# A change to a kernel

A Trainium2 kernel in raw Bass. Each change is traced through the code before it is run; then its result is given, and at the end why.

## The inputs

The reference program's inputs, by name, type and shape:

~~~text
x: float32 [4, 512, 256]
ctx_1024: float32 [4, 1601, 256]
L0_attn_Wq: float32 [256, 1024]
L0_attn_Wk: float32 [256, 1024]
L0_attn_Wv: float32 [256, 1024]
L0_attn_Wo: float32 [1024, 256]
L0_attn_bo: float32 [256]
L0_attn_rel_pos_bias: float32 [16, 256]
L0_xattn_Wq: float32 [256, 256]
L0_xattn_bq: float32 [256]
L0_xattn_Wkv: float32 [512, 256]
L0_xattn_bkv: float32 [512]
L0_xattn_q_gamma: float32 [16]
L0_xattn_k_gamma: float32 [16]
L0_ffn_classifier_weight: float32 [40, 256]
L0_ffn_e_score_correction_bias: float32 [40]
L0_ffn_gate_up_proj: float32 [40, 256, 256]
L0_ffn_down_proj: float32 [32, 256, 128]
~~~

## The kernel

This version passes the check below. Parts that the changes do not touch are left out, as marked.

~~~python
import math
from collections import namedtuple
from contextlib import ExitStack
import concourse.bass as bass
from concourse import mybir
F32 = mybir.dt.float32
F32R = mybir.dt.float32r
I32 = mybir.dt.int32
ALU = mybir.AluOpType
ACT = mybir.ActivationFunctionType
AX = mybir.AxisListType
P = 128
B, T, D = 4, 512, 256
KD = D // P
TT = T // P
H = 16
# ... lines 17 to 22 left out
XD = D // H
E_ROUTED, E_ALL, TOP_K, INTER = 32, 40, 6, 128
ROUTE_SCALE = 2.5
TILES = B * TT
LN_EPS = 1e-5
RMS_EPS = 1.1920928955078125e-07
RSQRT_MAGIC = 0x5F3759DF
REGION = B * T
N_TILES = TILES * TOP_K + E_ROUTED
IDLE = 1 + E_ROUTED * REGION
TRASH = IDLE + P
# ... lines 34 to 40 stand in the diff
    def then_wait(self, ins):
        self.n += 1
        ins.then_inc(self.sem, 1)
        self.eng.wait_ge(self.sem, self.n)
def rsqrt(dve, chain, out, x, tmp, done=None):
    chain.then_wait(dve.tensor_scalar(out.bitcast(I32), x.bitcast(I32), -0.5, float(RSQRT_MAGIC),
                                      ALU.mult, ALU.add))
    for step in range(3):
        chain.then_wait(dve.scalar_tensor_tensor(out=tmp, in0=out, scalar=-0.5, in1=out,
                                                 op0=ALU.mult, op1=ALU.mult))
        chain.then_wait(dve.tensor_tensor(tmp, tmp, x, ALU.mult))
        last = dve.scalar_tensor_tensor(out=out, in0=tmp, scalar=1.5, in1=out,
                                        op0=ALU.add, op1=ALU.mult)
        if step == 2 and done is not None:
            last.then_inc(done, 1)
        else:
            chain.then_wait(last)
def layernorm(dve, chain, out, x, tiles, stats, mean_var, var, rstd, tmp, done=None):
    for t in range(tiles):
        last = dve.bn_stats(stats[:, t, :], x[:, t, :])
    chain.then_wait(last)
    for t in range(tiles):
        last = dve.bn_aggr(mean_var[:, t, :], stats[:, t, :])
    chain.then_wait(last)
    chain.then_wait(dve.tensor_scalar(var, mean_var[:, 0:tiles, 1], LN_EPS, None, ALU.add))
    rsqrt(dve, chain, rstd, var, tmp)
    for t in range(tiles):
        last = dve.tensor_scalar(out[:, t, :], x[:, t, :], mean_var[:, t, 0:1], rstd[:, t:t + 1],
                                 ALU.subtract, ALU.mult)
        if done is not None and t % TT == TT - 1:
            last.then_inc(done, 1)
    return last
def self_attention(nc, held, x, wq, wk, wv, wo, bo, bias_rev, ext_scratch, x1, rows, parts):
    STEPS = PAIRS * TT
    LAG_T = 2
    LAG_PV = 4
    SLOTS = 6
# ... lines 78 to 81 left out
    LOAD_X_AT = 15
# ... lines 83 to 88 left out
    LAST = STEPS * B + LOAD_X_AT + 1
# ... lines 90 to 110 left out
    with ExitStack() as ctx:
        def sb(name, shape, dt=F32):
            return ctx.enter_context(nc.sbuf_tensor("sa_" + name, shape, dt))
        def bank(name):
            return ctx.enter_context(nc.psum_tensor("sa_" + name, [P, 512], F32))
        def sem(name):
            return held.enter_context(nc.semaphore("sa_" + name))
        ident = sb("ident", [P, P])
# ... lines 119 to 123 left out
        x_sb = sb("x", [P, TT, D])
# ... lines 125 to 135 left out
        stats = sb("stats", [P, TT, 6])
        mean_var = sb("mean_var", [P, TT, 2])
        var = sb("var", [P, TT])
        rstd = sb("rstd", [P, TT])
        tmp = sb("tmp", [P, TT])
# ... lines 141 to 162 left out
        xn_ready = sem("xn_ready")
# ... lines 164 to 180 left out
        filled = sem("filled")
# ... lines 182 to 184 left out
        def wait_out(eng, f):
            if act_out[f]:
                eng.wait_ge(fill_out_act, act_out[f])
            if dve_out[f]:
                eng.wait_ge(fill_out, dve_out[f])
# ... lines 190 to 531 left out
def cross_attention(nc, held, finished, psum_left, x1, ctx_t, wq_t, bq, wkv_t, bkv, q_gamma, k_gamma, x2, cls_t, score_bias, rows,
# ... lines 533 to 535 left out
    QUADS = H // 4
    KT = -(-M_KEYS // P)
    GROUPS = [(0, 4), (4, 8), (8, 12), (12, KT)]
    KB_OF = [0, 1, 0, 2]
    SLOTS = QUADS * KT
    LAG_PV = 2
# ... lines 542 to 545 left out
    SPAN_AT = [0, 400, 800, M_KEYS - SPAN]
# ... lines 547 to 565 left out
    LOAD_X_AT = 15
    STORE_AT = 6
    NORM_X_AT = 44
    O_AT = 4
    PRO_BANKS = [6, 7, 0, 1, 2, 3, 4, 5]
# ... lines 571 to 577 stand in the diff
    ROUTE_LOAD_AT = {(B - 2, 30): 0, (B - 2, 32): 1, (B - 1, 16): 2}
    ROUTE_NORM_AT = {(B - 2, 38): 0, (B - 1, 1): 1, (B - 1, 17): 2}
# ... lines 580 to 585 left out
    HUGE = 3.0e38
# ... lines 587 to 604 left out
    act_out, dve_out, prepared, before = {}, {}, {}, {}
    n_act = n_dve = 0
    for b in range(-1, B + 1):
        for s in slots_of(b):
            group = (b * SLOTS + s - LAG_PV) // KT
# ... lines 610 to 627 left out
    with ExitStack() as ctx:
        def sb(name, shape, dt=F32):
            return ctx.enter_context(nc.sbuf_tensor("xa_" + name, shape, dt))
        def sem(name):
            return held.enter_context(nc.semaphore("xa_" + name))
# ... lines 633 to 635 left out
        x_sb = sb("x", [P, TT, D])
# ... lines 637 to 647 left out
        ident = sb("ident", [P, P])
        ones = sb("ones", [P, P], F32R)
        stats = sb("stats", [P, TT, 6])
        mean_var = sb("mean_var", [P, TT, 2])
        var = sb("var", [P, TT])
        rstd = sb("rstd", [P, TT])
        tmp = sb("tmp", [P, TT])
# ... lines 655 to 671 left out
        o_norm = sb("o_norm", [P, TT, 4, XD])
# ... lines 673 to 680 left out
        packed = packed_area.rearrange("p (t w) -> p t w", w=ROW)
        meta = packed[:, :, D:].rearrange("p t (a k) -> p t a k", k=TOP_K)
# ... lines 683 to 691 left out
        picks, weights, choice = by_expert(raw[0][:], 0), by_expert(raw[0][:], 160), with_sentinels(raw[0][:], 320)
        place, left = by_expert(raw[1][:], 0), with_sentinels(raw[1][:], 160)
        ones_r, earlier_r, mask = piece(ct_hi[0][:], 0, P), piece(ct_hi[0][:], P, P), by_expert(ct_hi[0][:], 2 * P)
        counted = [piece(ct_hi[1][:], i * 200, 200) for i in range(2)]
        at = ROUTED * TT * ROW
        cls = piece(k_area[:], at, KD * E_ALL).rearrange("p (c e) -> p c e", c=KD)
        bias_row = piece(k_area[:], at + 80, E_ALL)
# ... lines 699 to 705 left out
        zero_w = sb("zero_w", [P, TT])
        banks = ctx.enter_context(nc.psum_tensor("xa_banks", [P, 8, 512], F32))
# ... lines 708 to 713 left out
        const_ready = sem("const_ready")
# ... lines 715 to 719 left out
        xn_ready = sem("xn_ready")
# ... lines 721 to 744 left out
        x2_part = sem("x2_part")
# ... lines 746 to 748 left out
        router_in = sem("router_in")
# ... lines 750 to 754 left out
        mask_ready = sem("mask_ready")
        row_ready = sem("row_ready")
# ... lines 757 to 762 left out
        def wait_out(eng, f):
            if act_out[f]:
                eng.wait_ge(prep_out_act, act_out[f])
            if dve_out[f]:
                eng.wait_ge(prep_out, dve_out[f])
# ... lines 768 to 828 left out
        def run_gpsimd(pool, more_consts):
# ... lines 830 to 898 left out
            def send(n):
# ... lines 900 to 902 left out
                pool.indirect_dma_start(
                    out=rows, out_offset=bass.IndirectOffsetOnAxis(ap=place_i[:, t, k:k + 1], axis=0),
                    in_=packed[:, t, :], in_offset=None).then_inc(sent[0], 16)
            pool.wait_ge(wkv_in, 16)
            chain.then_wait(pool.memset(ident[:], 0.0))
            chain.then_wait(pool.memset(xt[:, 0, 0:P], 0.0))
            pool.affine_select(out=ident[:], in_=ident[:], compare_op=ALU.not_equal, fill=1.0,
                               base=0, pattern=[[-1, P]], channel_multiplier=1
                               ).then_inc(const_ready, 1)
            pool.wait_ge(const_ready, 1)
            for j in range(4):
                chain.then_wait(pool.memset(xt[ROWS * j:ROWS * j + 1, 0, 0:P], 1.0))
            pool.tensor_copy(ones[:], xt[:, 0, 0:P]).then_inc(const_ready, 1)
            finished(pool)
            for v in v_one:
                last = pool.memset(v[:, :, :, XD:XD + 1], 1.0)
            last.then_inc(const_ready, 1)
            sends = 0
            for b in range(-1, B + 1):
                nb = b + 1
                for s in slots_of(b):
# ... lines 924 to 929 stand in the diff
                        cols = x_sb[:, :, (g % QUADS) * 4 * XD:(g % QUADS + 1) * 4 * XD]
                        pool.tensor_tensor(cols, cols, o_norm[:].rearrange("p t j d -> p t (j d)"),
                                           ALU.add).then_inc(x2_part, 1)
                    if 0 <= b < B and s == STORE_AT:
                        pool.wait_ge(x_in, 16 * (b + 1))
                        pool.tensor_tensor(x_sb[:], x_sb[:],
# ... lines 936 to 1263 left out
        def run_vector(dve):
# ... lines 1265 to 1368 left out
            def evacuate(b, s):
# ... lines 1370 to 1419 left out
                else:
                    group = (b * SLOTS + s) // KT - 1
                    heads = banks[:, bank, :].rearrange("p (t j d) -> p t j d", t=TT, j=4)
                    chain.then_wait(dve.reciprocal(rec[:], heads[:, :, :, XD:XD + 1]
                                                   .rearrange("p t j d -> p t (j d)")))
                    if group >= 1:
                        dve.wait_ge(x2_part, group)
# ... lines 1427 to 1432 stand in the diff
                          ).then_inc(xn_ready, 1)
            def shift(b):
                for n in range(2 * H * TT):
                    h, t, half = n // (2 * TT), n // 2 % TT, n % 2
                    dve.wait_ge(max_psum, 2 * H * TT * b + n + 1)
                    dve.tensor_reduce(maxima[:, h, t, half:half + 1],
                                      banks[:, 2 * (n % 2):2 * (n % 2) + 2, 0:SPAN],
                                      AX.XY, ALU.max).then_inc(max_ready, 1)
# ... lines 1441 to 1476 left out
            for b in range(-1, B + 1):
# ... lines 1478 to 1483 left out
                for s in slots_of(b):
# ... lines 1485 to 1488 left out
                    if j >= 0 and j % KT == KT - 1:
                        group = j // KT
# ... lines 1491 to 1511 left out
                    if s == GAIN_Q_AT:
                        dve.tensor_tensor(q_heads, q_heads, gain[:].unsqueeze(1)
                                          .to_broadcast([P, TT * H, XD]), ALU.mult
                                          ).then_inc(q_ready, 1)
                    if s == NORM_X_AT and nb + 1 < B:
                        normalise_x(nb + 1)
        def through(eng):
# ... lines 1519 to 1532 stand in the diff
    H_RING = 3
    W_RING = 3
    Y_RING = 16
    SCATTERS = 8
    SUM_LOADS = 8
    EARLY = 40
# ... lines 1539 to 1545 stand in the diff
    with ExitStack() as ctx:
        def sb(name, shape, dt=F32):
            return ctx.enter_context(nc.sbuf_tensor("mo_" + name, shape, dt))
        def skip(name, n=None):
            sb("skip_" + name, [P, (SKIPS[name] if n is None else n) // 4])
        def sem(name):
            return held.enter_context(nc.semaphore("mo_" + name))
        scores = sb("scores", [P, TT, E_ALL])
        ident = sb("ident", [P, P])
        ones = sb("ones", [P, P])
        ones_r = sb("ones_r", [P, P], F32R)
        earlier = sb("earlier", [P, P])
        earlier_r = sb("earlier_r", [P, P], F32R)
        numbers = sb("numbers", [P, E_ROUTED * TILES], I32)
        region_at = sb("region_at", [P, E_ALL])
        trash_at = sb("trash_at", [P, TT, TOP_K])
# ... lines 1562 to 1568 stand in the diff
        same = sb("same", [P, TT, TOP_K, E_ALL])
        choice = sb("choice", [P, TT, E_ALL + SENTINELS])
# ... lines 1571 to 1577 stand in the diff
        place_i = sb("place_i", [P, TT, TOP_K], I32)
        zero_w = sb("zero_w", [P, TT])
        stats = sb("stats", [P, TT, 6])
        mean_var = sb("mean_var", [P, TT, 2])
# ... lines 1582 to 1603 stand in the diff
        dest = sb("dest", [P, N_TILES], I32)
        skip("end_rows", 64)
        w_all = sb("w_all", [P, E_ROUTED * (KD * 2 * INTER + D)])
        DOWN_AT = E_ROUTED * KD * 2 * INTER
        acc = sb("acc", [P, TT * LAST, D])
        xs_t = [sb(f"xs_t{i}", [P, KD, P]) for i in range(T_RING)]
        silu = [sb(f"silu{i}", [P, P]) for i in range(2)]
        gu = [sb(f"gu{i}", [P, KD * 2 * INTER]) for i in range(W_RING)]
        hidden_t = [sb(f"hidden_t{i}", [P, P]) for i in range(H_RING)]
        y = [sb(f"y{i}", [P, D]) for i in range(Y_RING)]
# ... lines 1614 to 1633 stand in the diff
        diag_ready = sem("diag_ready")
        diag_psum = sem("diag_psum")
        steer_ready = sem("steer_ready")
# ... lines 1637 to 1643 left out
        y_psum = sem("y_psum")
        own_ready = sem("own_ready")
# ... lines 1646 to 1652 stand in the diff
        meta = packed[:, :, D:].rearrange("p t (a k) -> p t a k", k=TOP_K)
        def tokens(t):
            return own_x[:, t - TT * LAST, :] if t >= TT * LAST else acc[:, t, :]
        def load_weights(sp, lo, hi):
            at, n = lo * KD * 2 * INTER, (hi - lo) * KD * 2 * INTER
            sp.dma_start(w_all[:, at:at + n], gate_up_p[:, at:at + n]).then_inc(w_in, 16)
# ... lines 1659 to 1661 left out
        def parts_landed(eng, t):
            eng.wait_ge(parts_in[t % SUM_LOADS], 16 * (t // SUM_LOADS + 1))
        def tile_landed(eng, t):
            eng.wait_ge(y_sent[t % SCATTERS], 16 * (t // SCATTERS + 1))
        def run_sync(sp):
            kept.through(sp)
            load_weights(sp, FIRST_WEIGHTS, E_ROUTED)
            for i in range(2):
                at = i * E_ROUTED // 2 * D
                sp.dma_start(w_all[:, DOWN_AT + at:DOWN_AT + at + E_ROUTED // 2 * D],
                             down_p[:, at:at + E_ROUTED // 2 * D]).then_inc(w_in, 16)
            kept.stored(sp)
            sp.wait_ge(sent[0], 16 * SENT_BEFORE)
            sp.wait_ge(steer_ready, 1)
# ... lines 1676 to 1682 stand in the diff
                    sp.wait_ge(own_ready, t - X_RING + 1)
                at = sp.value_load(steer[0:1, t:t + 1], min_val=1, max_val=IDLE)
                sp.dma_start(xs[:, t % X_RING, :], rows[bass.ds(at, P), :]).then_inc(xs_in[t % X_RING], 16)
            for i in range(SCATTERS):
                sp.wait_ge(y_sent[i], 16 * (N_TILES // SCATTERS))
            for t in range(TILES):
                at = SPARE + t * P * TOP_K
# ... lines 1690 to 1695 left out
            for b in range(B):
                sp.wait_ge(out_ready, 1 + max(SUM_ORDER.index(t) for t in range(TT * (b + 1))))
                sp.dma_start(out_v[:, TT * b:TT * (b + 1), :],
                             own_x[:] if b == LAST else acc[:, TT * b:TT * (b + 1), :]).then_inc(out_done, 16)
            sp.wait_ge(out_done, 16 * B)
        def more_consts(pool):
# ... lines 1702 to 1710 left out
            chain.then_wait(pool.memset(ident[:], 0.0))
            chain.then_wait(pool.affine_select(out=ident[:], in_=ident[:], compare_op=ALU.not_equal,
                                               fill=1.0, base=0, pattern=[[-1, P]], channel_multiplier=1))
            pool.memset(ones[:], 1.0).then_inc(const_ready, 1)
            pool.wait_ge(const_ready, 1)
            chain.then_wait(pool.tensor_copy(ones_r[:], ones[:]))
            chain.then_wait(pool.affine_select(out=earlier[:], in_=ones[:], compare_op=ALU.is_gt, fill=0.0,
                                               base=0, pattern=[[1, P]], channel_multiplier=-1))
            chain.then_wait(pool.tensor_copy(earlier_r[:], earlier[:]))
            chain.then_wait(pool.memset(region_at[:, E_ROUTED:], FAR))
            numbered(region_at[:, 0:E_ROUTED], [[REGION, E_ROUTED]], 1, 0)
            numbered(trash_at[:], [[P * TOP_K, TT], [P, TOP_K]], TRASH + TT * LAST * TOP_K * P, 1)
# ... lines 1723 to 1729 stand in the diff
            pool.wait_ge(own_ready, t + 1)
            pool.wait_ge(y_ready, t + 1)
            pool.indirect_dma_start(
# ... lines 1733 to 1738 stand in the diff
                pool.indirect_dma_start(
                    out=rows, out_offset=bass.IndirectOffsetOnAxis(ap=place_i[:, t, k:k + 1], axis=0),
                    in_=packed[:, t, :], in_offset=None).then_inc(sent[1], 16)
                if n >= ALONE:
                    send_tile(pool, n - ALONE)
            for t in range(TT * TOP_K - ALONE, N_TILES):
                send_tile(pool, t)
        def run_tensor(pe):
            def keep_busy(n):
# ... lines 1748 to 1760 stand in the diff
                    last = pe.matmul(banks[:, 4, t * E_ALL:(t + 1) * E_ALL], xt[:, c, t * P:(t + 1) * P],
# ... lines 1762 to 1780 stand in the diff
                pe.wait_ge(xs_in[t % X_RING], 16 * (t // X_RING + 1))
                if t >= 2:
                    pe.wait_ge(t_out, t - 1)
                for c in range(KD):
                    last = pe.transpose(banks[:, t % 2, c * P:(c + 1) * P],
                                        xs[:, t % X_RING, c * P:(c + 1) * P], ident[:])
                last.then_inc(t_psum, 1)
            def front(t):
# ... lines 1789 to 1792 left out
                for half in range(2):
                    for c in range(KD):
                        at = c * 2 * INTER + half * INTER
# ... lines 1796 to 1818 left out
            for n, t in enumerate(SUMS_PE):
# ... lines 1820 to 1822 left out
                for k in range(TOP_K):
                    at = (t * TOP_K + k) * D
                    last = pe.matmul(banks[:, n % 2, 0:D], ident[:], w_all[:, at:at + D],
# ... lines 1826 to 1836 stand in the diff
                    act.wait_ge(gu_psum, t - T_RING + 1)
                act.activation(xs_t[t % T_RING][:].rearrange("p c n -> p (c n)"), banks[:, t % 2, 0:KD * P],
                               ACT.Copy).then_inc(t_out, 1)
            def copy_weights(t):
                e = act.value_load(steer[0:1, N_TILES + t:N_TILES + t + 1], min_val=0, max_val=E_ROUTED - 1)
# ... lines 1842 to 1845 left out
            act.wait_ge(steer_ready, 1)
# ... lines 1847 to 1850 left out
            for t in range(N_TILES):
# ... lines 1852 to 1856 left out
                    act.wait_ge(h_ready, t - 1)
# ... lines 1858 to 1883 stand in the diff
            for t in range(TT):
                last = dve.max(top[:, t, :], choice[:, t, :])
            chain.then_wait(last)
# ... lines 1887 to 1952 stand in the diff
                                              .to_broadcast([P, TT, E_ALL]), ALU.add))
            chain.then_wait(dve.tensor_tensor(place[:], place[:], mask[:].bitcast(F32), ALU.mult))
# ... lines 1955 to 1957 left out
            chain.then_wait(dve.tensor_tensor(
                same[:], place[:].unsqueeze(2).to_broadcast([P, TT, TOP_K, E_ALL]),
                six[:, :, 0:TOP_K].unsqueeze(3).to_broadcast([P, TT, TOP_K, E_ALL]), ALU.is_equal))
            chain.then_wait(dve.tensor_tensor(
                same[:], same[:], weights[:].unsqueeze(2).to_broadcast([P, TT, TOP_K, E_ALL]), ALU.mult))
# ... lines 1963 to 1974 stand in the diff
                    dve.wait_ge(xs_in[n % X_RING], 16 * (n // X_RING + 1))
                chain.then_wait(dve.tensor_tensor(hit[:], xs[:, i:i + 2, D:D + TOP_K],
                                                  row_no[:, t:t + 2].unsqueeze(2).to_broadcast([P, 2, TOP_K]),
# ... lines 1978 to 1981 left out
                chain.then_wait(dve.tensor_reduce(own[:, t:t + 2, :], hits[:], AX.X, ALU.add))
# ... lines 1983 to 1996 left out
            for t in range(N_TILES):
# ... lines 1998 to 2000 left out
                if t >= 2:
# ... lines 2002 to 2009 stand in the diff
                    dve.wait_ge(sum_psum, n + 1)
                    dve.tensor_tensor(tokens(t), banks[:, n % 2, 0:D], tokens(t), ALU.add
                                      ).then_inc(out_ready, 1)
                    continue
# ... lines 2014 to 2020 left out
def decoder_layer(nc, x, ctx_t, wq, wk, wv, wo, bo, bias_rev, xwq_t, xbq, xwkv_t, xbkv, q_gamma,
# ... lines 2022 to 2024 left out
    x2 = nc.dram_tensor("x2", (B, T, D), F32).ap()
    rows = nc.dram_tensor("rows", (TRASH + TILES * TOP_K * P, ROW), F32).ap()
    parts = nc.dram_tensor("parts", (SPARE + B * T * TOP_K, D), F32).ap()
    with nc.sbuf_tensor("picked", [P, E_ALL], F32R) as picked, nc.semaphore("sent0") as sent0, \
            nc.semaphore("sent1") as sent1:
        layers(nc, x, wq, wk, wv, wo, bo, bias_rev, ext_scratch, x1, rows, parts, ctx_t, xwq_t, xbq, xwkv_t,
               xbkv, q_gamma, k_gamma, x2, cls_t, score_bias, picked, (sent0, sent1), gate_up_p, down_p, out)
def layers(nc, x, wq, wk, wv, wo, bo, bias_rev, ext_scratch, x1, rows, parts, ctx_t, xwq_t, xbq, xwkv_t,
           xbkv, q_gamma, k_gamma, x2, cls_t, score_bias, picked, sent, gate_up_p, down_p, out):
    with ExitStack() as held:
        own, weights_used, finished, psum_left = self_attention(
            nc, held, x, wq, wk, wv, wo, bo, bias_rev, ext_scratch, x1, rows, parts)
        cross, first_loads, first_halves, first_norm, kept = cross_attention(
# ... lines 2038 to 2103 left out
~~~

## The check

Each version is built for the chip and then run in the instruction-level simulator with its race detector on. The run must end, and the outputs must be finite and agree with the reference within bounds. A version can fail by a data race, a semaphore race, a deadlock, NaN or inf, wrong values, a read of memory that it has not written, or a refusal by the build. The simulator fills memory that was never written with NaN and refuses most reads of bytes that still belong to an earlier tile.

## Change 1, to the kernel above

~~~diff
--- before.py
+++ after.py
@@ -34,7 +34,7 @@
 SPARE = N_TILES * P
 ROW = D + 3 * TOP_K
 Programs = namedtuple("Programs", "sync gpsimd tensor scalar vector")
-Kept = namedtuple("Kept", "x_sb cls bias_row router_in through stored")
+Kept = namedtuple("Kept", "x_sb cls bias_row router_in through stored sent_ready")
 class Chain:
     def __init__(self, eng, sem):
         self.eng, self.sem, self.n = eng, sem, 0
@@ -571,7 +571,7 @@
     ROUTED = B - 1
     ROUTE = {(B - 2, 42): ("rx", 0, 0), (B - 2, 44): ("rx", 0, 1), (B - 2, 45): ("rl", 0, 0),
              (B - 2, 51): ("rk", 0, 0), (B - 1, 6): ("rx", 1, 0), (B - 1, 7): ("rx", 1, 1),
-             (B - 1, 10): ("rl", 1, 0), (B - 1, 15): ("rk", 1, 0), (B - 1, 22): ("rx", 2, 0),
+             (B - 1, 10): ("rl", 1, 0), (B - 1, 19): ("rk", 1, 0), (B - 1, 22): ("rx", 2, 0),
              (B - 1, 23): ("rx", 2, 1), (B - 1, 26): ("rl", 2, 0), (B - 1, 32): ("rk", 2, 0)}
     ROUTE_CONSTS_AT = (B - 2, 36)
     ROUTE_LOADS_AT = (B - 2, 30)
@@ -924,6 +924,8 @@
                     step = step_of(b, s)
                     if step is not None and step[0] == "o":
                         g = (b * SLOTS + s) // KT - 1
+                        if g == QUADS * B - 1:
+                            continue
                         if g % QUADS == 0:
                             pool.wait_ge(x_bv_ready, g // QUADS + 1)
                         wait_out(pool, fill_at[b, s])
@@ -1427,6 +1429,11 @@
                     dve.tensor_tensor(o_norm[:], heads[:, :, :, 0:XD],
                                       rec[:].unsqueeze(3).to_broadcast([P, TT, 4, XD]), ALU.mult
                                       ).then_inc(prep_out, 1)
+                    if group == QUADS * B - 1:
+                        wait_out(dve, f)
+                        cols = x_sb[:, :, (QUADS - 1) * 4 * XD:]
+                        dve.tensor_tensor(cols, cols, o_norm[:].rearrange("p t j d -> p t (j d)"), ALU.add
+                                          ).then_inc(x2_part, 1)
             def normalise_x(batch):
                 dve.wait_ge(x_norm_in, 16 * (batch + 1))
                 layernorm(dve, chain, xn, xn, TT, stats, mean_var, var[:], rstd[:], tmp[:]
@@ -1519,14 +1526,16 @@
             eng.wait_ge(x2_part, QUADS * B)
         def stored(eng):
             eng.wait_ge(xr_out, 16 * ROUTED)
+        def sent_ready(eng):
+            eng.wait_ge(row_ready, ROUTED)
         return (Programs(run_sync, run_gpsimd, run_tensor, run_scalar, run_vector), first_loads, first_halves,
-                first_norm, Kept(x_sb, cls, bias_row, router_in, through, stored))
+                first_norm, Kept(x_sb, cls, bias_row, router_in, through, stored, sent_ready))
 def experts(nc, held, kept, sent, x2, gate_up_p, down_p, rows, parts, picked, out):
     SENTINELS = 2
     LAST = B - 1
     HUGE = 3.0e38
     FAR = 1.0e6
-    TO_WHOLE = 1.5 * 2 ** 23
+    TO_TILES = 1.5 * 2 ** 23 * P
     ZEROS = 16
     X_RING = 6
     T_RING = 3
@@ -1539,7 +1548,9 @@
     AHEAD = 2
     SENT_BEFORE = LAST * TT * TOP_K
     ALONE = 12
+    TOKENS_AT = {56: 0, 72: 1, 88: 2}
     FIRST_WEIGHTS = 22
+    EARLY_STEPS = 24
     SKIPS = {"x": 4096, "to_send": 288 + 14 * D * 4}
     SUMS_PE = [t for t in range(TILES - 1) if t % 3 == 1]
     SUM_ORDER = sorted(range(TILES), key=lambda t: t + 2.5 if t in SUMS_PE else t)
@@ -1562,7 +1573,11 @@
         spare_no = sb("spare_no", [P, TT, TOP_K])
         tile_no = sb("tile_no", [P, 1])
         spare_at = sb("spare_at", [P, N_TILES])
-        skip("end_consts", 2560)
+        is_late = sb("is_late", [P, 1])
+        late_rows = sb("late_rows", [P, 1])
+        caps = sb("caps", [P, 2])
+        first_row = sb("first_row", [P, 2])
+        skip("end_consts", 2432)
         skip("x")
         packed = sb("packed", [P, TT, ROW])
         xt = sb("xt", [P, KD, T])
@@ -1571,7 +1586,7 @@
         left = sb("left", [P, TT, E_ALL + SENTINELS])
         top = sb("top", [P, TT, 8])
         mask = sb("mask", [P, TT, E_ALL], F32R)
-        counted = sb("counted", [P, TT + 1, E_ALL], F32R)
+        counted = sb("counted", [P, TT, E_ALL], F32R)
         weights = sb("weights", [P, TT, E_ALL])
         place = sb("place", [P, TT, E_ALL])
         six = sb("six", [P, TT, 8])
@@ -1582,22 +1597,26 @@
         var = sb("var", [P, TT])
         rstd = sb("rstd", [P, TT])
         tmp = sb("tmp", [P, TT])
-        counts = sb("counts", [P, 2, E_ROUTED])
-        padded = [sb(f"padded{i}", [P, 2, ZEROS + E_ROUTED]) for i in range(3)]
-        is_early = sb("is_early", [P, 1])
-        is_late = sb("is_late", [P, 1])
-        slot_no = sb("slot_no", [P, 1])
+        counts = sb("counts", [P, E_ROUTED])
+        early_n = [sb(f"early_n{i}", [P, ZEROS + E_ROUTED]) for i in range(3)]
+        all_n = [sb(f"all_n{i}", [P, ZEROS + E_ROUTED]) for i in range(3)]
         taken = sb("taken", [P, E_ROUTED])
-        ends = sb("ends", [P, 2, E_ROUTED])
-        steps = sb("steps", [P, 2, E_ROUTED])
+        swap = sb("swap", [P, E_ROUTED])
+        early_ends = sb("early_ends", [P, E_ROUTED])
+        early_steps = sb("early_steps", [P, E_ROUTED])
+        ends = sb("ends", [P, E_ROUTED])
+        steps = sb("steps", [P, E_ROUTED])
+        class_mean = sb("class_mean", [P, TT, E_ALL])
+        row_max = sb("row_max", [P, TT])
+        row_sum = sb("row_sum", [P, TT])
+        row_rec = sb("row_rec", [P, TT])
         below = sb("below", [P, 2, E_ROUTED])
         found = sb("found", [P, 2])
-        since = sb("since", [P, 1])
         at_e = sb("at_e", [P, 2])
         diag = sb("diag", [P, 2, P])
         row_no = sb("row_no", [P, N_TILES])
         steer = sb("steer", [1, 2 * N_TILES], I32)
-        skip("end_router", 5056)
+        skip("end_router", 4608)
         skip("to_send")
         xs = sb("xs", [P, X_RING, ROW])
         own = sb("own", [P, N_TILES, 2])
@@ -1614,20 +1633,22 @@
         hit = sb("hit", [P, 2, TOP_K])
         hits = sb("hits", [P, 2, 2, TOP_K])
         own_x = kept.x_sb
-        n_tiles = padded[2][:, :, ZEROS:]
         banks = ctx.enter_context(nc.psum_tensor("mo_banks", [P, 8, 512], F32))
         acc_in = sem("acc_in")
         w_in = sem("w_in")
         const_ready = sem("const_ready")
         pool_chain = sem("pool_chain")
         dve_chain = sem("dve_chain")
-        xn_ready = sem("xn_ready")
+        early_psum = sem("early_psum")
+        early_out = sem("early_out")
+        early_ready = sem("early_ready")
         xt_psum = sem("xt_psum")
         xt_out = sem("xt_out")
         lg_psum = sem("lg_psum")
         shifted = sem("shifted")
         exp_ready = sem("exp_ready")
         mask_ready = sem("mask_ready")
+        counted_ready = sem("counted_ready")
         rank_psum = sem("rank_psum")
         row_ready = sem("row_ready")
         count_psum = sem("count_psum")
@@ -1646,7 +1667,6 @@
         y_ready = sem("y_ready")
         y_sent = [sem(f"y_sent{i}") for i in range(SCATTERS)]
         parts_in = [sem(f"parts_in{i}") for i in range(SUM_LOADS)]
-        zero_done = sem("zero_done")
         out_ready = sem("out_ready")
         sum_psum = sem("sum_psum")
         out_done = sem("out_done")
@@ -1676,7 +1696,9 @@
             for t in range(N_TILES):
                 if t == EARLY:
                     sp.wait_ge(sent[1], 16 * TT * TOP_K)
-                    sp.dma_start(acc[:], x2.rearrange("b (t p) d -> p (b t) d", p=P)[:, 0:TT * LAST, :]
+                if t in TOKENS_AT:
+                    b = TOKENS_AT[t]
+                    sp.dma_start(acc[:, TT * b:TT * (b + 1), :], x2[b].rearrange("(t p) d -> p t d", p=P)
                                  ).then_inc(acc_in, 16)
                 if t >= X_RING:
                     sp.wait_ge(t_psum, t - X_RING + 1)
@@ -1723,7 +1745,51 @@
             numbered(spare_no[:], [[P * TOP_K, TT], [1, TOP_K]], SPARE + TT * LAST * P * TOP_K, TOP_K)
             numbered(tile_no[:], [[0, 1]], 0, 1)
             numbered(spare_at[:], [[P, N_TILES]], 0, 1)
+            chain.then_wait(pool.tensor_scalar(is_late[:], tile_no[:], float(EARLY), None, ALU.is_ge))
+            pool.tensor_scalar(late_rows[:], is_late[:], -float(P), None, ALU.mult)
+            pool.memset(caps[:, 0:1], float(IDLE))
+            pool.memset(caps[:, 1:2], float(E_ROUTED - 1))
+            pool.memset(first_row[:, 1:2], 0.0)
             pool.nop().then_inc(const_ready, 1)
+        def early_tiles(pool):
+            chain = Chain(pool, early_ready)
+            late = is_late[:].to_broadcast([P, E_ROUTED])
+            pool.memset(choice[:, :, E_ALL:], HUGE)
+            for i in range(3):
+                pool.memset(early_n[i][:, 0:ZEROS], 0.0)
+                last = pool.memset(all_n[i][:, 0:ZEROS], 0.0)
+            chain.then_wait(last)
+            pool.tensor_copy(counted[:, 0, :], picked[:].bitcast(F32))
+            chain.then_wait(pool.tensor_copy(meta[:, :, 2, :], spare_no[:]))
+            filled_n = early_n[2][:, ZEROS:]
+            pool.wait_ge(early_out, 1)
+            chain.then_wait(pool.tensor_scalar(counts[:], counts[:], 0.5 - 0.5 * P, TO_TILES, ALU.add, ALU.add))
+            chain.then_wait(pool.tensor_scalar(filled_n, counts[:], TO_TILES, 1.0 / P, ALU.subtract, ALU.mult))
+            held = early_n[2]
+            for i in range(5):
+                at = ZEROS - 2 ** i
+                chain.then_wait(pool.tensor_tensor(early_n[i % 2][:, ZEROS:], held[:, ZEROS:],
+                                                   held[:, at:at + E_ROUTED], ALU.add))
+                held = early_n[i % 2]
+            filled = held[:, ZEROS:]
+            chain.then_wait(pool.tensor_scalar(taken[:], filled, float(EARLY), None, ALU.min))
+            chain.then_wait(pool.tensor_tensor(swap[:], taken[:], filled, ALU.add))
+            chain.then_wait(pool.tensor_scalar(swap[:], swap[:], -1.0, float(EARLY), ALU.mult, ALU.add))
+            chain.then_wait(pool.tensor_tensor(swap[:], swap[:], late, ALU.mult))
+            chain.then_wait(pool.tensor_tensor(early_ends[:], swap[:], filled, ALU.add))
+            chain.then_wait(pool.tensor_copy(swap[:], filled_n))
+            chain.then_wait(pool.tensor_tensor(swap[:, 0:E_ROUTED - 1], swap[:, 0:E_ROUTED - 1], taken[:, 1:], ALU.add))
+            chain.then_wait(pool.tensor_tensor(swap[:, 0:E_ROUTED - 1], swap[:, 0:E_ROUTED - 1],
+                                               taken[:, 0:E_ROUTED - 1], ALU.subtract))
+            chain.then_wait(pool.tensor_tensor(swap[:], swap[:], late, ALU.mult))
+            chain.then_wait(pool.tensor_tensor(swap[:], swap[:], filled_n, ALU.subtract))
+            chain.then_wait(pool.tensor_scalar(early_steps[:], swap[:], float(P), float(REGION), ALU.mult, ALU.add))
+            chain.then_wait(pool.tensor_scalar(first_row[:, 0:1], taken[:, 0:1], -float(EARLY), None, ALU.add))
+            chain.then_wait(pool.tensor_tensor(first_row[:, 0:1], first_row[:, 0:1], is_late[:], ALU.mult))
+            chain.then_wait(pool.tensor_tensor(first_row[:, 0:1], first_row[:, 0:1], tile_no[:], ALU.add))
+            chain.then_wait(pool.tensor_scalar(first_row[:, 0:1], first_row[:, 0:1], float(P), 1.0,
+                                               ALU.mult, ALU.add))
+            return chain.n
         def send_tile(pool, t):
             if t >= SCATTERS:
                 tile_landed(pool, t - SCATTERS)
@@ -1733,6 +1799,9 @@
                 out=parts, out_offset=bass.IndirectOffsetOnAxis(ap=dest[:, t:t + 1], axis=0),
                 in_=y[t % Y_RING][:], in_offset=None).then_inc(y_sent[t % SCATTERS], 16)
         def run_gpsimd(pool):
+            kept.through(pool)
+            kept.stored(pool)
+            assert early_tiles(pool) == EARLY_STEPS
             pool.wait_ge(row_ready, 1)
             for n in range(TT * TOP_K):
                 t, k = divmod(n, TOP_K)
@@ -1748,13 +1817,20 @@
                 for _ in range(n):
                     pe.matmul(banks[:, 3, 0:P], ident[:], ident[:], start=True, stop=True)
             pe.wait_ge(const_ready, 2)
-            keep_busy(24)
-            pe.wait_ge(xn_ready, 1)
+            kept.sent_ready(pe)
+            pe.matmul(banks[:, 2, 0:E_ROUTED], ones_r[:], picked[:, 0:E_ROUTED], start=True, stop=True
+                      ).then_inc(early_psum, 1)
+            pe.wait_ge(kept.router_in, 32)
+            for c in range(KD):
+                last = pe.matmul(banks[:, 5, 0:E_ALL], ones[:], kept.cls[:, c, :], start=(c == 0), stop=(c == KD - 1))
+            last.then_inc(early_psum, 1)
+            keep_busy(3)
+            kept.through(pe)
             for c in range(KD):
                 for t in range(TT):
-                    last = pe.transpose(banks[:, c, t * P:(t + 1) * P], packed[:, t, c * P:(c + 1) * P], ident[:])
+                    last = pe.transpose(banks[:, c, t * P:(t + 1) * P], own_x[:, t, c * P:(c + 1) * P], ident[:])
                 last.then_inc(xt_psum, 1)
-            pe.wait_ge(kept.router_in, 32)
+            keep_busy(2)
             pe.wait_ge(xt_out, KD)
             for t in range(TT):
                 for c in range(KD):
@@ -1762,19 +1838,23 @@
                                      kept.cls[:, c, :], start=(c == 0), stop=(c == KD - 1))
             last.then_inc(lg_psum, 1)
             keep_busy(20)
+            pe.wait_ge(early_ready, 2)
             pe.wait_ge(mask_ready, 1)
-            pe.matmul(banks[:, 7, 0:E_ROUTED], ones_r[:], counted[:, 0, 0:E_ROUTED], start=True, stop=True)
-            pe.matmul(banks[:, 7, E_ROUTED:2 * E_ROUTED], ones_r[:], counted[:, TT, 0:E_ROUTED],
-                      start=True, stop=True).then_inc(count_psum, 1)
+            pe.matmul(banks[:, 7, 0:E_ROUTED], ones_r[:], counted[:, 0, 0:E_ROUTED], start=True, stop=False)
+            for t in range(TT):
+                last = pe.matmul(banks[:, 7, 0:E_ROUTED], ones_r[:], mask[:, t, 0:E_ROUTED],
+                                 start=False, stop=(t == TT - 1))
+            last.then_inc(count_psum, 1)
+            pe.wait_ge(counted_ready, 1)
             pe.matmul(banks[:, 6, 0:TT * E_ALL], earlier_r[:], mask[:].rearrange("p t e -> p (t e)"),
                       start=True, stop=False)
-            pe.matmul(banks[:, 6, 0:TT * E_ALL], ones_r[:], counted[:, 0:TT, :].rearrange("p t e -> p (t e)"),
+            pe.matmul(banks[:, 6, 0:TT * E_ALL], ones_r[:], counted[:].rearrange("p t e -> p (t e)"),
                       start=False, stop=True).then_inc(rank_psum, 1)
-            keep_busy(26)
+            keep_busy(8)
             pe.wait_ge(diag_ready, 1)
             pe.matmul(banks[:, 5, 0:2 * N_TILES], ones[:], diag[:].rearrange("p a t -> p (a t)"),
                       start=True, stop=True).then_inc(diag_psum, 1)
-            keep_busy(12)
+            keep_busy(16)
             pe.wait_ge(steer_ready, 1)
             pe.wait_ge(w_in, 16 * 5)
             def turn_rows(t):
@@ -1826,11 +1906,15 @@
                                      start=(k == 0), stop=(k == TOP_K - 1))
                 last.then_inc(sum_psum, 1)
         def run_scalar(act):
+            act.wait_ge(early_psum, 1)
+            act.activation(counts[:], banks[:, 2, 0:E_ROUTED], ACT.Copy).then_inc(early_out, 1)
             for c in range(KD):
                 act.wait_ge(xt_psum, c + 1)
                 act.activation(xt[:, c, :], banks[:, c, :], ACT.Copy).then_inc(xt_out, 1)
             act.wait_ge(shifted, 1)
             act.activation(scores[:], scores[:], ACT.Exp).then_inc(exp_ready, 1)
+            act.wait_ge(const_ready, 2)
+            act.activation(silu[0][:, 0:1], ident[:, 0:1], ACT.Silu)
             def copy_rows(t):
                 act.wait_ge(t_psum, t + 1)
                 if t >= T_RING:
@@ -1858,26 +1942,37 @@
                 act.activation(silu[t % 2][:], banks[:, 2 + t % 2, 0:P], ACT.Silu).then_inc(silu_ready, 1)
         def run_vector(dve):
             chain = Chain(dve, dve_chain)
+            def normalise(t):
+                return dve.tensor_scalar(packed[:, t, 0:D], own_x[:, t, :], mean_var[:, t, 0:1], rstd[:, t:t + 1],
+                                         ALU.subtract, ALU.mult)
             kept.through(dve)
             kept.stored(dve)
-            layernorm(dve, chain, packed[:, :, 0:D], own_x, TT, stats, mean_var, var[:], rstd[:], tmp[:]
-                      ).then_inc(xn_ready, 1)
-            dve.memset(choice[:, :, E_ALL:], HUGE)
-            for i in range(3):
-                dve.memset(padded[i][:, :, 0:ZEROS], 0.0)
-            dve.wait_ge(const_ready, 2)
-            dve.tensor_copy(counted[:, 0, :], picked[:].bitcast(F32))
-            dve.tensor_copy(meta[:, :, 2, :], spare_no[:])
+            for t in range(TT):
+                last = dve.bn_stats(stats[:, t, :], own_x[:, t, :])
+            chain.then_wait(last)
+            for t in range(TT):
+                last = dve.bn_aggr(mean_var[:, t, :], stats[:, t, :])
+            chain.then_wait(last)
+            dve.wait_ge(early_psum, 2)
+            dve.tensor_tensor(class_mean[:], banks[:, 5, 0:E_ALL].unsqueeze(1).to_broadcast([P, TT, E_ALL]),
+                              mean_var[:, :, 0:1].to_broadcast([P, TT, E_ALL]), ALU.mult)
+            chain.then_wait(dve.tensor_scalar(var[:], mean_var[:, 0:TT, 1], LN_EPS, None, ALU.add))
+            rsqrt(dve, chain, rstd[:], var[:], tmp[:])
             dve.wait_ge(lg_psum, 1)
             logits = banks[:, 4, 0:TT * E_ALL].rearrange("p (t e) -> p t e", e=E_ALL)
-            chain.then_wait(dve.tensor_reduce(tmp[:], logits, AX.X, ALU.max))
-            dve.tensor_tensor(scores[:], logits, tmp[:].unsqueeze(2).to_broadcast([P, TT, E_ALL]), ALU.subtract
+            chain.then_wait(dve.tensor_tensor(scores[:], logits, class_mean[:], ALU.subtract))
+            chain.then_wait(dve.tensor_reduce(row_max[:], scores[:], AX.X, ALU.max))
+            chain.then_wait(dve.tensor_tensor(scores[:], scores[:], row_max[:].unsqueeze(2)
+                                              .to_broadcast([P, TT, E_ALL]), ALU.subtract))
+            dve.tensor_tensor(scores[:], scores[:], rstd[:].unsqueeze(2).to_broadcast([P, TT, E_ALL]), ALU.mult
                               ).then_inc(shifted, 1)
+            normalise(0)
             dve.wait_ge(kept.router_in, 32)
+            dve.wait_ge(early_ready, 2)
             dve.wait_ge(exp_ready, 1)
-            chain.then_wait(dve.tensor_reduce(var[:], scores[:], AX.X, ALU.add))
-            chain.then_wait(dve.reciprocal(rstd[:], var[:]))
-            chain.then_wait(dve.tensor_tensor(scores[:], scores[:], rstd[:].unsqueeze(2)
+            chain.then_wait(dve.tensor_reduce(row_sum[:], scores[:], AX.X, ALU.add))
+            chain.then_wait(dve.reciprocal(row_rec[:], row_sum[:]))
+            chain.then_wait(dve.tensor_tensor(scores[:], scores[:], row_rec[:].unsqueeze(2)
                                               .to_broadcast([P, TT, E_ALL]), ALU.mult))
             chain.then_wait(dve.tensor_tensor(choice[:, :, 0:E_ALL], scores[:], kept.bias_row.unsqueeze(1)
                                               .to_broadcast([P, TT, E_ALL]), ALU.add))
@@ -1887,66 +1982,47 @@
             for t in range(TT):
                 last = dve.match_replace(left[:, t, :], top[:, t, :], choice[:, t, :], -HUGE)
             chain.then_wait(last)
-            chain.then_wait(dve.tensor_tensor(mask[:], left[:, :, 0:E_ALL], choice[:, :, 0:E_ALL],
-                                              ALU.not_equal))
-            dve.wait_ge(const_ready, 2)
-            dve.memset(steps[:, 1, E_ROUTED - 1:], 0.0)
-            dve.tensor_scalar(is_early[:], tile_no[:], float(EARLY), None, ALU.is_lt)
-            chain.then_wait(dve.tensor_scalar(is_late[:], tile_no[:], float(EARLY), None, ALU.is_ge))
-            chain.then_wait(dve.scalar_tensor_tensor(out=slot_no[:], in0=is_late[:], scalar=-float(EARLY),
-                                                     in1=tile_no[:], op0=ALU.mult, op1=ALU.add))
-            for t in range(TT):
+            dve.tensor_tensor(mask[:], left[:, :, 0:E_ALL], choice[:, :, 0:E_ALL], ALU.not_equal
+                              ).then_inc(mask_ready, 1)
+            dve.wait_ge(mask_ready, 1)
+            for t in range(TT - 1):
                 last = dve.tensor_tensor(counted[:, t + 1, :], counted[:, t, :].bitcast(F32),
                                          mask[:, t, :].bitcast(F32), ALU.add)
-                if t == TT - 1:
-                    last.then_inc(mask_ready, 1)
-                else:
+                if t < TT - 2:
                     chain.then_wait(last)
+            last.then_inc(counted_ready, 1)
+            n_tiles = all_n[2][:, ZEROS:]
+            dve.wait_ge(count_psum, 1)
+            chain.then_wait(dve.tensor_scalar(ends[:], banks[:, 7, 0:E_ROUTED], 0.5 * P - 0.5, TO_TILES,
+                                              ALU.add, ALU.add))
+            chain.then_wait(dve.tensor_scalar(n_tiles, ends[:], TO_TILES, 1.0 / P, ALU.subtract, ALU.mult))
+            held = all_n[2]
+            for i in range(5):
+                at = ZEROS - 2 ** i
+                chain.then_wait(dve.tensor_tensor(all_n[i % 2][:, ZEROS:], held[:, ZEROS:],
+                                                  held[:, at:at + E_ROUTED], ALU.add))
+                held = all_n[i % 2]
+            all_tiles = held[:, ZEROS:]
+            dve.wait_ge(early_ready, EARLY_STEPS)
+            dve.scalar_tensor_tensor(out=steps[:], in0=n_tiles, scalar=late_rows[:], in1=early_steps[:],
+                                     op0=ALU.mult, op1=ALU.add)
+            chain.then_wait(dve.scalar_tensor_tensor(out=ends[:], in0=all_tiles, scalar=is_late[:],
+                                                     in1=early_ends[:], op0=ALU.mult, op1=ALU.add))
+            chain.then_wait(dve.tensor_scalar(below[:, 1, :], ends[:], tile_no[:], None, ALU.is_le))
+            chain.then_wait(dve.tensor_tensor(below[:, 0, :], below[:, 1, :], steps[:], ALU.mult))
+            chain.then_wait(dve.tensor_reduce(found[:], below[:], AX.X, ALU.add))
+            chain.then_wait(dve.tensor_tensor(found[:], found[:], first_row[:], ALU.add))
+            chain.then_wait(dve.tensor_tensor(at_e[:], found[:], caps[:], ALU.min))
+            dve.tensor_tensor(diag[:], ident[:].unsqueeze(1).to_broadcast([P, 2, P]),
+                              at_e[:].unsqueeze(2).to_broadcast([P, 2, P]), ALU.mult).then_inc(diag_ready, 1)
+            normalise(1)
             dve.scalar_tensor_tensor(out=weights[:], in0=mask[:].bitcast(F32), scalar=ROUTE_SCALE, in1=scores[:],
                                      op0=ALU.mult, op1=ALU.mult)
-            dve.wait_ge(count_psum, 1)
-            dve.tensor_scalar(counts[:, 0, :], banks[:, 7, 0:E_ROUTED], 1.0 / P, 0.5 / P - 0.5, ALU.mult, ALU.add)
-            chain.then_wait(dve.tensor_scalar(counts[:, 1, :], banks[:, 7, E_ROUTED:2 * E_ROUTED], 1.0 / P,
-                                              0.5 - 0.5 / P, ALU.mult, ALU.add))
-            chain.then_wait(dve.tensor_scalar(counts[:], counts[:], TO_WHOLE, None, ALU.add))
-            chain.then_wait(dve.tensor_scalar(n_tiles, counts[:], TO_WHOLE, None, ALU.subtract))
-            held = padded[2]
-            for i in range(5):
-                at = ZEROS - 2 ** i
-                chain.then_wait(dve.tensor_tensor(padded[i % 2][:, :, ZEROS:], held[:, :, ZEROS:],
-                                                  held[:, :, at:at + E_ROUTED], ALU.add))
-                held = padded[i % 2]
-            filled, all_tiles = held[:, 0, ZEROS:], held[:, 1, ZEROS:]
-            chain.then_wait(dve.tensor_scalar(taken[:], filled, float(EARLY), None, ALU.min))
-            dve.scalar_tensor_tensor(out=slot_no[:], in0=taken[:, 0:1], scalar=is_late[:], in1=slot_no[:],
-                                     op0=ALU.mult, op1=ALU.add)
-            dve.tensor_tensor(steps[:, 1, 0:E_ROUTED - 1], taken[:, 1:], taken[:, 0:E_ROUTED - 1], ALU.subtract)
-            chain.then_wait(dve.scalar_tensor_tensor(out=ends[:, 1, :], in0=all_tiles, scalar=float(EARLY),
-                                                     in1=taken[:], op0=ALU.add, op1=ALU.subtract))
-            chain.then_wait(dve.tensor_tensor(steps[:, 1, :], steps[:, 1, :], n_tiles[:, 1, :], ALU.subtract))
-            dve.tensor_tensor(ends[:, 0, :], filled, ends[:, 1, :], ALU.subtract)
-            chain.then_wait(dve.scalar_tensor_tensor(out=steps[:, 0, :], in0=n_tiles[:, 0, :], scalar=-1.0,
-                                                     in1=steps[:, 1, :], op0=ALU.mult, op1=ALU.subtract))
-            dve.scalar_tensor_tensor(out=ends[:, 0, :], in0=ends[:, 0, :], scalar=is_early[:], in1=ends[:, 1, :],
-                                     op0=ALU.mult, op1=ALU.add)
-            chain.then_wait(dve.scalar_tensor_tensor(out=steps[:, 0, :], in0=steps[:, 0, :], scalar=is_early[:],
-                                                     in1=steps[:, 1, :], op0=ALU.mult, op1=ALU.add))
-            chain.then_wait(dve.tensor_scalar(below[:, 0, :], ends[:, 0, :], tile_no[:], None, ALU.is_le))
-            chain.then_wait(dve.tensor_tensor(below[:, 1, :], below[:, 0, :], steps[:, 0, :], ALU.mult))
-            chain.then_wait(dve.tensor_reduce(found[:], below[:], AX.X, ALU.add))
-            chain.then_wait(dve.tensor_tensor(since[:], slot_no[:], found[:, 1:2], ALU.add))
-            chain.then_wait(dve.tensor_scalar(since[:], since[:], float(P), 1.0, ALU.mult, ALU.add))
-            chain.then_wait(dve.scalar_tensor_tensor(out=at_e[:, 0:1], in0=found[:, 0:1], scalar=float(REGION),
-                                                     in1=since[:], op0=ALU.mult, op1=ALU.add))
-            dve.tensor_scalar(at_e[:, 1:2], found[:, 0:1], float(E_ROUTED - 1), None, ALU.min)
-            chain.then_wait(dve.tensor_scalar(at_e[:, 0:1], at_e[:, 0:1], float(IDLE), None, ALU.min))
-            dve.tensor_tensor(diag[:], ident[:].unsqueeze(1).to_broadcast([P, 2, P]),
-                              at_e[:].unsqueeze(2).to_broadcast([P, 2, P]), ALU.mult).then_inc(diag_ready, 1)
             dve.wait_ge(diag_psum, 1)
-            dve.tensor_copy(steer[:], banks[0:1, 5, 0:2 * N_TILES])
-            dve.tensor_scalar(row_no[:], banks[:, 5, 0:N_TILES], tile_no[:], None, ALU.add
-                              ).then_inc(steer_ready, 1)
-            dve.wait_ge(steer_ready, 1)
+            dve.tensor_copy(steer[:], banks[0:1, 5, 0:2 * N_TILES]).then_inc(steer_ready, 1)
+            chain.then_wait(dve.tensor_scalar(row_no[:], banks[:, 5, 0:N_TILES], tile_no[:], None, ALU.add))
+            normalise(2)
+            normalise(3)
             dve.wait_ge(rank_psum, 1)
             ranks = banks[:, 6, 0:TT * E_ALL].rearrange("p (t e) -> p t e", e=E_ALL)
             chain.then_wait(dve.tensor_tensor(place[:], ranks, region_at[:].unsqueeze(1)
@@ -1963,12 +2039,6 @@
             chain.then_wait(dve.tensor_tensor(meta[:, :, 0, :], six[:, :, 0:TOP_K], trash_at[:], ALU.min))
             dve.tensor_copy(place_i[:], meta[:, :, 0, :])
             dve.tensor_reduce(meta[:, :, 1, :], same[:], AX.X, ALU.add).then_inc(row_ready, 1)
-            chain.then_wait(dve.tensor_reduce(zero_w[:], weights[:, :, E_ROUTED:], AX.X, ALU.add))
-            for t in range(TT):
-                last = dve.scalar_tensor_tensor(out=own_x[:, t, :], in0=packed[:, t, 0:D],
-                                                scalar=zero_w[:, t:t + 1], in1=own_x[:, t, :],
-                                                op0=ALU.mult, op1=ALU.add)
-            last.then_inc(zero_done, 1)
             def owned(t):
                 i = t % X_RING
                 for n in (t, t + 1):
@@ -2002,8 +2072,13 @@
                     weigh(t - 2)
             weigh(N_TILES - 2)
             weigh(N_TILES - 1)
-            dve.wait_ge(zero_done, 1)
-            dve.wait_ge(acc_in, 16)
+            chain.then_wait(dve.tensor_reduce(zero_w[:], weights[:, :, E_ROUTED:], AX.X, ALU.add))
+            for t in range(TT):
+                last = dve.scalar_tensor_tensor(out=own_x[:, t, :], in0=packed[:, t, 0:D],
+                                                scalar=zero_w[:, t:t + 1], in1=own_x[:, t, :],
+                                                op0=ALU.mult, op1=ALU.add)
+            chain.then_wait(last)
+            dve.wait_ge(acc_in, 16 * LAST)
             for t in SUM_ORDER:
                 if t in SUMS_PE:
                     n = SUMS_PE.index(t)
~~~

### Trace

1. Hunks in order.
- `Kept` gains `sent_ready`; ("rk",1,0) moves from slot 15 to slot 19 of batch B-1.
- Pool skips group 15's addition into `x_sb`; DVE performs it and increments `x2_part`.
- `TO_TILES` replaces `TO_WHOLE`; `acc` is loaded in three DMAs at t = 56, 72, 88.
- New SBUF: `late_rows`, `caps`, `first_row`, `early_n`, `all_n`, `swap`, `class_mean` and others; `is_late` moves to the constants; the skips shrink.
- New semaphores: `early_psum`, `early_out`, `early_ready`, `counted_ready`; `xn_ready` and `zero_done` go.
- Pool gets `early_tiles`; PE uses banks 2 and 5 early and transposes `own_x` into banks 0 and 1.
- ACT writes `counts` and does a first Silu; DVE is reordered, and `steer_ready` moves to the `steer` copy.

2. Slot move. `SLOTS` is 4*KT and (B-2,51) is a legal slot; KT = 13 fits. Does rk at 19 cross something harmful? It now follows the route norm for batch 2 at slot 17 and precedes ("rx",2,0) at 22 and ("rl",2,0) at 26. `at = ROUTED * TT * ROW` suggests one row area per routed batch, so norm 2 need not overwrite batch 1's rows. The definition of `packed_area` and the fill numbering are left out.

3. Group 15. QUADS*B = 16. Can `x2_part` be met by mixed increments? Pool gives 1..15. DVE executes `dve.wait_ge(x2_part, group)` with 15 before writing `o_norm`, then `wait_out(dve, f)`, then gives 16. The wait on 15 orders the pool additions before the DVE one, and `wait_out` covers the DVE's own write of `o_norm`. The sixteenth increment is unique. `x_bv_ready` was only needed at g = 12, already inside the 15.

4. Space. `end_consts`: four tensors padded to 32 bytes are 128, and 2560-2432 = 128. Router: old counts 256, padded 1152, is_early/is_late/slot_no/since 128, taken 128, ends 256, steps 256 give 2176. New: counts 128, early_n and all_n 1152, taken through steps (six of 128) 768, class_mean 640, three row vectors 96 give 2784, so +608. `counted` loses 160. Net +448 = 5056-4608. Later addresses stay put.

5. Pool constants. `late_rows`, `caps` and `first_row[:, 1:2]` precede `pool.nop().then_inc(const_ready, 1)`. The PSUM page of the Trainium skill warns that a nop's increment is not completion. Who reads them? DVE, only after `early_ready` reaches 24, through increments on later pool engine instructions in a FIFO queue. `is_late` is chained itself. The nop is not what these readers rely on.

6. `early_tiles` count: memsets 1, meta copy 2, two scalars 4, five doublings 9, taken 10, swap 11, 12, 13, early_ends 14, copy 15, 16, 17, 18, 19, early_steps 20, first_row 21 to 24. `EARLY_STEPS = 24` agrees. It waits for `early_out`, from ACT, from `early_psum`, from PE's first matmul. Up to its own wait on `early_ready`, PE needs `const_ready`, `row_ready`, `router_in`, `through` and ACT's `xt_out`, none of which needs `early_ready`. No cycle. All operands are SBUF, as the pool requires.

7. Arithmetic. TO_TILES = 1.5*2^30 has fp32 spacing 128. Early: c-63.5 gives c = 127 → 0, c = 128 → 1, c = 0 → 0. All: c+63.5 gives 1 → 1, 128 → 1, 129 → 2. For i = 4, `at` is 0 and the zeros cover 0:16. `early_n[2]` is not overwritten by doublings into 0,1,0,1,0. Late rows: early_ends = 40-taken, plus all_tiles; early rows: filled. Late step: REGION + P*(taken next - taken - n_tiles), last column without taken. Early step: REGION - P*filled_n. First row late: P*(tile_no-40+taken0)+1. These equal the removed formulas; caps are IDLE and 31.

8. Norm identity. cls summed by `ones` is in bank 5; `logits - mean*sum`, less its maximum, times positive `rstd`, equals the former shifted logits. `early_psum` 2 precedes the bank 5 read, which has one PSUM input. `rstd` is chained before use. `row_sum` and `row_rec` no longer overwrite `rstd`, which normalise(1..3) needs.

9. Counts and ranks. PE waits `early_ready` 2 and `mask_ready`, then accumulates counted[0] plus four masks in bank 7 with one start. `counted` t = 0,1 chain and t = 2 increments `counted_ready`, before the rank matmul of 160 columns. Sentinels and `all_n` zeros come with step 1, inside the `early_ready` 2 waited by DVE.

10. `steer_ready` now fires before DVE's `row_no` read of bank 5. Can PE write bank 5 meanwhile? `keep_busy` uses bank 3, transposes use t%2, and Silu reads `banks[:, 2 + t % 2, 0:P]`, so gate and up plausibly share banks 2 and 3. An output fed by `hidden_t` in bank 5 would wait for DVE's product, later than `row_no`. The front's destination lines are left out.

11. Early writes without the old waits. ACT writes `counts` after `early_psum` 1, which rests on `row_ready` 3 but not `through` or `stored`; `xt` is written after `through` but not `stored`. PE writes banks 2 and 5 before `through`, as DVE may still read group 15's bank. PE and ACT have passed their own cross-attention programs, leaving, among others, DVE's last evacuation, Pool's group 14 addition, pool sends and x stores as possible overlaps. The addresses and last bank are left out; nothing printed shows an overlap. `picked` likewise relies on an unprinted write before `row_ready`.

12. Tail. `acc_in` 16*LAST = 48 is the full sum of three DMAs, whose x2 source follows `kept.stored(sp)`. The own_x update is chained before the token sums; its PE and normalise readers ended earlier. The first Silu reads `ident` after `const_ready` 2 and writes `silu[0]`, which ACT later overwrites itself.

13. Weighing: counts, bytes and formulas agree, and no certain fault appears. The riskiest new access is ACT's early `counts` write together with banks 2 and 5 before `through`; `sent_ready` and the engines' queue positions bound it, though not fully in print. The bank 5 read after `steer_ready` comes next, closed for `hidden_t` outputs by the DVE product. A data race would be the likeliest failure; the forecast is a pass.

Verdict before the run: it passes the check (chance of passing: 72 in 100).

### Result

The version passed the check. It also gave the right result on a Trainium2 chip.

## Why change 1 passed

A near version failed with a data race:

~~~text
RaceCondition: Single-core race (core 0)
READ(mo_scores) without proper synchronization with prior op WRITE(mo_scores) which is Activation instruction #1050, but this READ is only synchronized with Activation instructions through #1049.
Prior Instruction I-27607 : ACT Activation wait:S[mo_shifted]>=1 out=[dt.float32@mo_scores_set:[[160, 128], [1, 160]]] in=[dt.float32@mo_scores_set:[[160, 128], [1, 160]], 0, 1, 0] func=ActivationFunctionType.Exp  update:S[mo_exp_ready]++1
Current Instruction I-27608 : ACT Activation out=[dt.float32@mo_silu0_set:[[128, 128], [1, 1]]] in=[dt.float32@mo_scores_set:[[160, 128], [1, 1]], 0, 1, 0] func=ActivationFunctionType.Silu 
~~~

From that version to this one:

~~~diff
--- before.py
+++ after.py
@@ -1574,5 +1574,9 @@
         tile_no = sb("tile_no", [P, 1])
         spare_at = sb("spare_at", [P, N_TILES])
-        skip("end_consts", 2560)
+        is_late = sb("is_late", [P, 1])
+        late_rows = sb("late_rows", [P, 1])
+        caps = sb("caps", [P, 2])
+        first_row = sb("first_row", [P, 2])
+        skip("end_consts", 2432)
         skip("x")
         packed = sb("packed", [P, TT, ROW])
@@ -1597,12 +1601,8 @@
         early_n = [sb(f"early_n{i}", [P, ZEROS + E_ROUTED]) for i in range(3)]
         all_n = [sb(f"all_n{i}", [P, ZEROS + E_ROUTED]) for i in range(3)]
-        is_late = sb("is_late", [P, 1])
-        late_rows = sb("late_rows", [P, 1])
-        caps = sb("caps", [P, 2])
         taken = sb("taken", [P, E_ROUTED])
         swap = sb("swap", [P, E_ROUTED])
         early_ends = sb("early_ends", [P, E_ROUTED])
         early_steps = sb("early_steps", [P, E_ROUTED])
-        first_row = sb("first_row", [P, 2])
         ends = sb("ends", [P, E_ROUTED])
         steps = sb("steps", [P, E_ROUTED])
@@ -1617,5 +1617,5 @@
         row_no = sb("row_no", [P, N_TILES])
         steer = sb("steer", [1, 2 * N_TILES], I32)
-        skip("end_router", 5056)
+        skip("end_router", 4608)
         skip("to_send")
         xs = sb("xs", [P, X_RING, ROW])
@@ -1914,5 +1914,6 @@
             act.wait_ge(shifted, 1)
             act.activation(scores[:], scores[:], ACT.Exp).then_inc(exp_ready, 1)
-            act.activation(silu[0][:, 0:1], scores[:, 0, 0:1], ACT.Silu)
+            act.wait_ge(const_ready, 2)
+            act.activation(silu[0][:, 0:1], ident[:, 0:1], ACT.Silu)
             def copy_rows(t):
                 act.wait_ge(t_psum, t + 1)
~~~

The easiest place to break is the Silu that ACT issues straight after Exp. It needs some input, and nothing on ACT waits for Exp: `exp_ready` is waited on by DVE. The near version read `scores[:, 0, 0:1]` there. The message names the pair: I-27607 writes `mo_scores` with Exp and I-27608 reads it with Silu, synchronised only through #1049 while Exp is #1050. The deciding rule comes from the message, since issue order on one engine did not count as an order. The Trainium skill's Vector engine page agrees in kind: it reports stale same-engine reads without a semaphore, among them a ScalarE accumulator output used as the next `scale`.

This version reads `ident[:, 0:1]` behind `act.wait_ge(const_ready, 2)`. Pool writes `ident` with a chained memset and a chained `affine_select`, both complete before the `ones` memset that gives the first `const_ready` increment. The wait therefore covers them without relying on the trailing nop. ACT does not write `ident`. The other output, `silu[0]`, is overwritten by the real Silu of tile 0, so the first value appears to be thrown away.

The near version also kept `is_late`, `late_rows`, `caps` and `first_row` among the router buffers and left the two skips at 2560 and 5056. The message says nothing of that layout, so this pair of runs does not show its effect.

The trace in hindsight. The forecast was right. Step 12 closed the real risk in one clause, "reads `ident` after `const_ready` 2". It did not say why the input may not be `scores`, and step 13 ranked two other accesses as riskier. Recounted: 24 chained steps, +608 - 160 = 448 bytes, 128 bytes in `end_consts`, spacing 128 at 1.5*2^30, and 16*3 = 48 for `acc_in`. Steps 2, 10 and 11 rested on left-out lines (the packed area, the front's banks, the addresses under `counts`). The pass in the simulator settles those doubts for its race detector, and the chip run gave the right result.

To carry over. When a throwaway activation is added behind another on the same engine, check that its input is not the output just issued without a wait, and that a completed, waited-for increment covers whoever wrote that input.
